# A change to a kernel

A Trainium2 kernel in Tile. Each change is traced through the code before it is run; then its result is given, and at the end why.

## The inputs

The reference program's inputs, by name, type and shape:

~~~text
x: float32 [64, 32, 256]
ctx_512: float32 [64, 257, 64]
L0_xattn_Wq: float32 [256, 256]
L0_xattn_Wkv_expand: float32 [512, 64]
L0_xattn_Wout: float32 [256, 256]
L0_attn_g_norm: float32 [256]
L0_attn_Wq: float32 [256, 2048]
L0_attn_Wkv: float32 [256, 256]
L0_attn_Wout: float32 [2048, 256]
L0_attn_g_out: float32 [256]
L0_ffn_Wr: float32 [16, 256]
L0_ffn_br: float32 [16]
L0_ffn_W1: float32 [1024, 256]
L0_ffn_W2: float32 [256, 1024]
L1_xattn_Wq: float32 [2048, 256]
L1_xattn_w_kc_q: float32 [16, 128, 192]
L1_xattn_w_kc_kv: float32 [16, 128, 64]
L1_xattn_W_qr: float32 [16, 192, 64]
L1_xattn_W_kr: float32 [16, 64, 64]
L1_xattn_Wo: float32 [256, 2048]
L1_attn_Wq: float32 [16, 256, 16]
L1_attn_bq: float32 [16, 16]
L1_attn_Wk: float32 [4, 256, 16]
L1_attn_bk: float32 [4, 16]
L1_attn_Wv: float32 [4, 256, 16]
L1_attn_bv: float32 [4, 16]
L1_ffn_router_w: float32 [256, 8]
L1_ffn_gate_w: float32 [8, 256, 512]
L1_ffn_up_w: float32 [8, 256, 512]
L1_ffn_down_w: float32 [8, 512, 256]
~~~

## The kernel

This version passes the check below. Parts that the changes do not touch are left out, as marked.

~~~python
from contextlib import ExitStack
import concourse.bass as bass
import concourse.tile as tile
from concourse import mybir
from concourse._compat import with_exitstack
F32 = mybir.dt.float32
AF = mybir.ActivationFunctionType
ALU = mybir.AluOpType
AX = mybir.AxisListType
PSUM = bass.MemoryType.PSUM
P = 128
B, S, D = 64, 32, 256
NT = B * S // P
NG = NT // 4
KC = D // P
NKV, DC = 257, 64
# ... lines 17 to 27 left out
V_GOUT, V_BR, V_BV, V_GN, V_BQ, V_BK = 0, 256, 272, 336, 338, 340
V_N = 342
def bc(ap, axis, n):
    shape = list(ap.shape)
    shape.insert(axis, n)
    return ap.unsqueeze(axis).to_broadcast(shape)
@with_exitstack
def perceiver_kernel(ctx: ExitStack, tc: tile.TileContext, a: dict, out: bass.AP):
    nc = tc.nc
    const = ctx.enter_context(tc.tile_pool(name="const", bufs=1))
    xtp = ctx.enter_context(tc.tile_pool(name="xtp", bufs=2))
    xnp = ctx.enter_context(tc.tile_pool(name="xnp", bufs=4))
    small = ctx.enter_context(tc.tile_pool(name="small", bufs=4))
    dram = ctx.enter_context(tc.tile_pool(name="dram", bufs=1, space=bass.MemoryType.DRAM))
# ... lines 42 to 44 left out
    wcp = wc.enter_context(tc.tile_pool(name="wcp", bufs=1, side="right"))
    wabp = wab.enter_context(tc.tile_pool(name="wabp", bufs=1, side="right"))
    wa = ExitStack()
    wap = wa.enter_context(tc.tile_pool(name="wap", bufs=1, side="right"))
    def weight(pool, name, shape):
        return pool.tile(shape, F32, name=name)
    def sm(name, shape):
        return small.tile(shape, F32, tag=name.split("_")[0], name=name)
    cst = const.tile([P, C_N], F32, name="cst")
    xf = [const.tile([P, DP], F32, tag=f"x{t}", name=f"x{t}") for t in range(NT)]
    xs = [x[:, :D] for x in xf]
    for t in range(4):
        nc.sync.dma_start(xs[t], a["x"][t * P : (t + 1) * P, :])
# ... lines 58 to 67 left out
    for o in range(KC):
        nc.sync.dma_start(
            a_kv[0:DC, o * P : (o + 1) * P].rearrange("p (r z) -> p r z", r=4),
# ... lines 71 to 74 left out
    def load_ctxa(g):
        src_ = a["ctxa"].rearrange("d (t c) -> d t c", c=P)[:, 4 * g : 4 * g + 4, :]
        nc.sync.dma_start(ctxa[0:DC, 4 * g : 4 * g + 4, :], src_)
        nc.sync.dma_start(ctxa[DC:P, 4 * g : 4 * g + 4, 0:64], src_[:, :, 64:P])
# ... lines 79 to 81 left out
    vec = const.tile([P, V_N], F32, name="vec")
    nc.sync.dma_start(vec, a["vecs"])
    for t in range(4, NT):
        nc.sync.dma_start(xs[t], a["x"][t * P : (t + 1) * P, :])
    for g in range(1, NG):
# ... lines 87 to 106 left out
    def rstd_of(mv, n, name, power=False):
        if power:
            rs = sm(f"lnr_{name}", [P, n])
            nc.gpsimd.tensor_scalar(rs, mv[:, :, 1], EPS, None, ALU.add)
            nc.gpsimd.tensor_tensor(rs, rs, mhalf[:, 0:n], ALU.pow)
            return rs
        ve = sm(f"lnv_{name}", [P, n])
        nc.vector.tensor_scalar_add(ve, mv[:, :, 1], EPS)
        sd = sm(f"lns_{name}", [P, n])
        nc.scalar.activation(sd, ve, AF.Sqrt)
        rs = sm(f"lnr_{name}", [P, n])
        nc.vector.reciprocal(rs, sd)
        return rs
    def stats(mv_slot, src, name):
        st = sm(f"lnb_{name}", [P, 6])
        nc.vector.bn_stats(st, src)
        nc.vector.bn_aggr(mv_slot, st)
    def ln_scale(mv, name, twice=False, power=False):
        rs = rstd_of(mv, 4, name, power)
        if twice:
            v2 = sm(f"lnw_{name}", [P, 4, 2])
            nc.vector.tensor_tensor(v2[:, :, 1], mv[:, :, 1], rs, ALU.mult)
            nc.vector.tensor_tensor(v2[:, :, 1], v2[:, :, 1], rs, ALU.mult)
            rs2 = rstd_of(v2, 4, f"{name}b", power)
            nc.vector.tensor_tensor(rs2, rs2, rs, ALU.mult)
            rs = rs2
        sh = sm(f"lnh_{name}", [P, 4])
        nc.vector.scalar_tensor_tensor(sh, mv[:, :, 0], -1.0, rs, ALU.mult, ALU.mult)
        return rs, sh
    def ln_out(x_, rs, sh, i, name, act=False):
        y = xnp.tile([P, D], F32, tag="xn", name=f"xn_{name}_{i}")
        if act:
            nc.scalar.activation(
                y, x_, AF.Identity, scale=rs[:, i : i + 1], bias=sh[:, i : i + 1]
            )
        else:
            nc.vector.scalar_tensor_tensor(
                y,
                x_,
                rs[:, i : i + 1],
                sh[:, i : i + 1].to_broadcast([P, D]),
                ALU.mult,
                ALU.add,
            )
        return y
    def ln_group(g, name, twice=False, act=False, power=False):
        mv = sm(f"lnm_{name}{g}", [P, 4, 2])
        for i in range(4):
# ... lines 155 to 160 stand in the diff
            tp = ps.tile([P, 512], F32, tag="mm", name=f"tp_{name}{g}_{k}")
            for i in range(4):
                nc.tensor.transpose(
                    tp[:, i * P : (i + 1) * P], xn[i][:, k * P : (k + 1) * P], ident
                )
            if gain is None:
                nc.scalar.copy(xT[:, k, :], tp)
            else:
                nc.scalar.activation(xT[:, k, :], tp, AF.Copy, scale=gain[:, k : k + 1])
        return xT
    def transposed_part(xn, xT, ps, k, name):
        tp = ps.tile([P, 512], F32, tag="mm", name=f"tp_{name}_{k}")
        for i in range(4):
            nc.tensor.transpose(tp[:, i * P : (i + 1) * P], xn[i][:, k * P : (k + 1) * P], ident)
        nc.scalar.copy(xT[:, k, :], tp)
    def softmax_rows(s_ps, t, work, name):
        s = work.tile([P, NH, S], F32, tag="s", name=f"s_{name}{t}")
        nc.vector.scalar_tensor_tensor(
            s.rearrange("p (r h) k -> p r (h k)", r=4),
            s_ps[:, :, :P],
            0.25,
            bc(caus4, 1, 4),
            ALU.mult,
            ALU.add,
        )
        mx = sm(f"mx_{name}{t}", [P, NH])
        nc.vector.tensor_reduce(mx, s, AX.X, ALU.max)
        nc.gpsimd.tensor_tensor(s, s, bc(mx, 2, S), ALU.subtract)
        return s
# ... lines 190 to 198 left out
    nc.vector.tensor_reduce(
        mask2, m8.rearrange("p (r w) -> p w r", r=4), AX.X, ALU.add
    )
    caus4 = const.tile([P, P], F32, name="caus4")
    nc.vector.tensor_copy(caus4.rearrange("p (h k) -> p h k", h=4), bc(caus, 1, 4))
# ... lines 204 to 210 left out
    def scores(s_ps, qT, kd, i):
        for o in range(KC):
            for j in range(4):
                for r in range(4):
                    rs = slice(32 * r, 32 * r + 32)
                    nc.tensor.matmul(
                        s_ps[j * S : (j + 1) * S, r, o * 64 : (o + 1) * 64],
                        qT[rs, o, i * P + j * S : i * P + (j + 1) * S],
                        kd[rs, o % kd.shape[1], 4 * i + j].rearrange("p w k -> p (w k)"),
                        start=True,
                        stop=True,
                        tile_position=(32 * r, 32 * j),
                    )
        return s_ps
    gn = vec[:, V_GN : V_GN + KC]
# ... lines 226 to 228 left out
    mbp = mbw.enter_context(tc.tile_pool(name="mbp", bufs=8))
    wb0 = ExitStack()
    kvp = wb0.enter_context(tc.tile_pool(name="wB0", bufs=2))
    def keys_norm(g):
        latT[g] = ln_group(g, "b", twice=True, act=True, power=g == 0)
    def keys_turn(g, ps):
        latT[g] = transposed(latT[g], ps, g, "b", gain=gn)
    def keys_of(g, ps, part):
        xT = latT[g]
        if part == 0:
            keys[g] = kvp.tile([P, 4, D], F32, tag="kv", name=f"kvb{g}"), sm(f"ssk_b{g}", [P, 4])
        kv, ssk = keys[g]
        for i in range(2 * part, 2 * part + 2):
            kv_ps = ps.tile([P, D], F32, tag="mm", name=f"kvp{g}_{i}")
# ... lines 243 to 251 left out
            junk = kvp.tile([P, P], F32, tag="junk", name=f"junkb{g}_{i}")
            nc.scalar.activation(junk, kv[:, i, :P], AF.Square, accum_out=ssk[:, i : i + 1])
        if part == 1:
            sk = sm(f"sk_b{g}", [P, 4])
            nc.scalar.activation(sk, ssk, AF.Sqrt, bias=keps, scale=1.0 / 16.0)
            rk = sm(f"rk_b{g}", [P, 4])
# ... lines 258 to 263 left out
        kT_ps = ps.tile([P, 512], F32, tag="mm", name=f"kTp{g}")
# ... lines 265 to 269 left out
    with tc.tile_pool(name="wA", bufs=2) as work, tc.tile_pool(
        name="psA", bufs=1, space=PSUM
    ) as ps1, tc.tile_pool(
        name="psA2", bufs=2, space=PSUM
    ) as ps2, tc.manual_schedule(
# ... lines 275 to 280 left out
    ):
# ... lines 282 to 290 left out
        nc.sync.dma_start(c_2, a["c_w2T"].rearrange("(f p) o -> p f o", p=P))
        c_r = const.tile([P, KC, 16], F32, name="c_r")
        nc.sync.dma_start(c_r, a["c_wrT"].rearrange("(k p) o -> p k o", p=P))
        feats, sc, vals, turned, ctxo = {}, {}, {}, {}, {}
        def group(g, part):
            if g >= NG:
                return
            if g not in feats:
                qT = work.tile([P, KC, 512], F32, tag="qT", name=f"qTa{g}")
                kd = work.tile([P, KC, 16, 2, S], F32, tag="kd", name=f"kda{g}")
# ... lines 301 to 308 stand in the diff
                if part == 1:
                    q_ps = ps2.tile([P, 512], F32, tag="mm", name=f"qa{g}_{o}")
                    for k in range(KC):
                        nc.tensor.matmul(
                            q_ps, a_q[:, k, osl], xT[:, k, :], start=(k == 0), stop=(k == KC - 1)
                        )
                    nc.scalar.copy(qT[:, o, :], q_ps)
                if part == 2:
                    k_ps = ps2.tile([P, 512], F32, tag="mm", name=f"ka{g}_{o}")
                    nc.tensor.matmul(
                        k_ps,
                        a_kv[0:DC, osl],
                        ctxa[0:DC, 4 * g : 4 * g + 4, :],
                        start=True,
                        stop=True,
                    )
                    for w in range(2):
                        nc.scalar.activation(
                            kd[:, o, :, w, :],
                            k_ps.rearrange("p (b k) -> p b k", b=16),
                            AF.Copy,
                            scale=mask2[:, w : w + 1],
                        )
        def score(t):
            g, i = divmod(t, 4)
            qT, kd, _ = feats[g]
            s_ps = ps1.tile([P, 4, 512], F32, tag="S", name=f"S_a{t}")
            scores(s_ps, qT, kd, i)
            sc[t] = softmax_rows(s_ps, t, work, "a")
        def power(t):
            nc.scalar.activation(sc[t], sc[t], AF.Exp)
        def share(t):
            s = sc[t]
            su = sm(f"su_a{t}", [P, NH])
            nc.vector.tensor_reduce(su, s, AX.X, ALU.add)
            ri = sm(f"ri_a{t}", [P, NH])
            nc.vector.reciprocal(ri, su)
            nc.gpsimd.tensor_tensor(s, s, bc(ri, 2, S), ALU.mult)
        def values(t):
            vd = vals[t] = work.tile([P, 4, 4, 4, NH], F32, tag="vd", name=f"vda{t}", bufs=3)
            v_ps = [ps2.tile([P, 512], F32, tag="mm", name=f"va{t}_{z}") for z in range(2)]
            for jj in range(2):
                for z in range(2):
                    zs = slice(64 * z, 64 * z + 64)
                    for r in range(4):
                        nc.tensor.matmul(
                            v_ps[z][32 * r : 32 * r + 32, jj * D : (jj + 1) * D],
# ... lines 356 to 361 left out
            for z in range(2):
                for jj in range(2):
                    nc.vector.tensor_tensor(
                        vd[:, 2 * z + jj],
                        v_ps[z][:, jj * D : (jj + 1) * D].rearrange(
                            "p (c h d) -> p c h d", c=4, h=4
                        ),
                        bc(bc(m4, 2, 16), 1, 4),
                        ALU.mult,
                    )
        def gather(t):
            pT, vd = turned.pop(t), vals.pop(t)
            o_ps = ps1.tile([P, KC, P], F32, tag="o", name=f"oa{t}")
# ... lines 375 to 384 left out
            oT = ctxo[t] = work.tile([P, KC, P], F32, tag="oT", name=f"oTa{t}")
            nc.scalar.copy(oT, o_ps)
        def project(t):
            oT = ctxo.pop(t)
            y_ps = ps1.tile([P, D], F32, tag="o", name=f"ya{t}")
            for k in range(KC):
                nc.tensor.matmul(
                    y_ps, oT[:, k, :], a_o[:, k, :], start=(k == 0), stop=(k == KC - 1)
                )
            nc.vector.tensor_add(xs[t], xs[t], y_ps)
# ... lines 395 to 408 stand in the diff
            12: [lambda: keys_of(0, ps2, 0)],
            13: [lambda: keys_of(0, ps2, 1)],
            15: [lambda: turn_keys(0, ps2)],
        }
        for t in range(NT + 2):
            if t + 1 < NT:
                score(t + 1)
            if t > 1:
                project(t - 2)
            if t + 1 < NT:
                values(t + 1)
            if t < NT:
                turned[t] = heads_on_partitions(sc.pop(t), ps1, t, work, "a")
            if t + 1 < NT:
# ... lines 423 to 429 stand in the diff
                step()
    wa.close()
    maskd = [dram.tile([16, 512], F32, name=f"maskd{g}") for g in range(NG)]
    choice = {}
    def choose_norm(g, act=True):
        choice[g] = ln_group(g, "r", act=act)
    def choose_turn(g, ps, work):
        xn = choice[g]
        xT = choice[g] = work.tile([P, KC, 512], F32, tag="xTr", name=f"xTr{g}", bufs=1)
        for k in range(KC):
            tp = ps.tile([P, 512], F32, tag="mm", name=f"tpr{g}_{k}")
# ... lines 441 to 446 left out
    def choose_blocks(g, ps, work):
        xT = choice[g]
        lg = work.tile([P, 4, 16], F32, tag="lg", name=f"lgc{g}", bufs=1)
        l_ps = ps.tile([P, 4, 16], F32, tag="mm", name=f"lpc{g}")
# ... lines 451 to 459 left out
        nc.vector.tensor_tensor(lg, l_ps, bc(vec[:, V_BR : V_BR + 16], 1, 4), ALU.add)
        mx = sm(f"mxc_{g}", [P, 4])
        nc.vector.tensor_reduce(mx, lg, AX.X, ALU.max)
        nc.vector.tensor_tensor(lg, lg, bc(mx, 2, 16), ALU.subtract)
        nc.scalar.activation(lg, lg, AF.Exp)
        su = sm(f"suc_{g}", [P, 4])
        nc.vector.tensor_reduce(su, lg, AX.X, ALU.add)
        ri = sm(f"ric_{g}", [P, 4])
        nc.vector.reciprocal(ri, su)
        nc.vector.tensor_tensor(lg, lg, bc(ri, 2, 16), ALU.mult)
        mask = work.tile([P, 4, 16], F32, tag="mask", name=f"maskc{g}", bufs=1)
        choice[g] = lg, mx, mask
    def choose_best(g, work, rounds):
        lg, mx, mask = choice[g]
        for r in rounds:
            nc.vector.tensor_reduce(mx, lg, AX.X, ALU.max)
            eq = work.tile([P, 4, 16], F32, tag="eq", name=f"eqc{g}_{r}", bufs=1)
            nc.vector.tensor_tensor(eq, lg, bc(mx, 2, 16), ALU.is_equal)
            nc.vector.tensor_tensor(eq, eq, bc(desc, 1, 4), ALU.mult)
            m2 = sm(f"m2c_{g}_{r}", [P, 4])
            nc.vector.tensor_reduce(m2, eq, AX.X, ALU.max)
            one = mask
            if r:
                one = work.tile([P, 4, 16], F32, tag="one", name=f"onec{g}_{r}", bufs=1)
            nc.vector.tensor_tensor(one, eq, bc(m2, 2, 16), ALU.is_equal)
            if r < 3:
                nc.vector.scalar_tensor_tensor(lg, one, -2.0, lg, ALU.mult, ALU.add)
            if r:
                nc.vector.tensor_add(mask, mask, one)
    def choose_store(g, ps, work):
        mask = choice.pop(g)[2]
        mT_ps = ps.tile([16, 512], F32, tag="mm", name=f"mTp{g}")
# ... lines 492 to 502 left out
    def hidden(g, f, xT, mb, h, ps, tag):
        h_ps = ps.tile([P, 512], F32, tag=tag, name=f"hp{g}_{f}")
# ... lines 505 to 514 left out
    def output(g, hs, i, ps, tag):
        y_ps = ps.tile([P, D], F32, tag=tag, name=f"yc{g}_{i}")
# ... lines 517 to 524 left out
        nc.vector.tensor_add(xs[4 * g + i], xs[4 * g + i], y_ps)
    RUNS = ((0, 0, 0, 0, 86), (0, 86, 1, 0, 42), (1, 0, 1, 42, 44), (1, 44, 2, 0, 84))
    LAST = 84
    ctd = dram.tile([DC, B, NKV], F32, name="ctd")
    nad = dram.tile([P, B, 2, DC], F32, name="nad")
    lkd = dram.tile([B, DC], F32, name="lkd")
# ... lines 531 to 534 left out
    for name, col in (("cosN", C_COSN), ("sinN", C_SINN)):
        tab = const.tile([P, 2, DC], F32, name=name)
        for c, p0, r, k0, n_k in RUNS:
            nc.sync.dma_start(
                tab[p0 : p0 + n_k, c, :],
                a["consts"][k0 : k0 + n_k, col + r * DC : col + (r + 1) * DC],
# ... lines 541 to 544 left out
    def fetch(t, work):
# ... lines 546 to 552 left out
        na = work.tile([P, 4, 2, DC], F32, tag="rna", name=f"rna{t}", bufs=1)
# ... lines 554 to 557 left out
    def rotate(t, work):
        ct, rt, na = fetched.pop(t)
        nt = work.tile([P, 4, 2, DC], F32, tag="rnt", name=f"rnt{t}", bufs=1)
        mul = nc.gpsimd.tensor_tensor
        mul(ct, ct, bc(cosT, 1, 2), ALU.mult)
        mul(rt, rt, bc(sinT, 1, 2), ALU.mult)
        mul(ct, ct, rt, ALU.add)
# ... lines 565 to 568 left out
        mul(nt[:, :, :, 0:32], na[:, :, :, 32:64], bc(sinN[:, :, 0:32], 1, 4), ALU.mult)
        mul(nt[:, :, :, 32:64], na[:, :, :, 0:32], bc(sinN[:, :, 32:64], 1, 4), ALU.mult)
        mul(na, na, bc(cosN, 1, 4), ALU.mult)
        mul(na, na, nt, ALU.add)
        nc.sync.dma_start(nad[:, 4 * t : 4 * t + 4], na)
    with tc.tile_pool(name="wB", bufs=2) as work, tc.tile_pool(
        name="psB", bufs=1, space=PSUM
    ) as ps1, tc.tile_pool(name="psB2", bufs=2, space=PSUM) as ps2, tc.manual_schedule(
# ... lines 577 to 582 left out
    ):
        def rotate_last():
            lk, lsw, lco, lsi = (
                work.tile([B, DC], F32, name=f"last{z}", bufs=1) for z in range(4)
# ... lines 587 to 591 left out
            for tab, col in ((lco, C_COSN), (lsi, C_SINN)):
                nc.sync.dma_start(
                    tab,
                    a["consts"][LAST : LAST + 1, col + 2 * DC : col + 3 * DC].to_broadcast([B, DC]),
# ... lines 596 to 598 left out
            nc.gpsimd.tensor_tensor(lk, lk, lsw, ALU.add)
# ... lines 600 to 605 left out
        def query_part(n_):
# ... lines 607 to 609 left out
            if h2 == 0:
                queries[pair] = work.tile([P, NH, 256], F32, tag="qT", name=f"qTb{pair}")
            qT = queries[pair]
            xT = latT[pair // 2]
            c0 = 256 * (pair % 2)
            q_ps = ps2.tile([P, 2, 256], F32, tag="mm", name=f"qb{pair}_{h2}")
# ... lines 616 to 626 left out
            nc.scalar.copy(qT[:, hsl, :], q_ps)
# ... lines 628 to 636 left out
        def similar(t):
            g, i = divmod(t, 4)
            kT = keys[g][0]
            qT, q2 = queries[t // 2], squares.pop(t)
            s_ps = ps1.tile([P, 512], F32, tag="S", name=f"Sb{t}")
            ss_ps = ps1.tile([P, 512], F32, tag="W", name=f"ssb{t}", bufs=4)
            for j in range(4):
                c0 = (t % 2) * P + j * S
                nc.tensor.matmul(
                    s_ps[j * S : (j + 1) * S, :],
                    kT[:, i * P + j * S : i * P + (j + 1) * S],
                    qT[:, :, c0 : c0 + S],
# ... lines 649 to 660 left out
            nc.scalar.activation(rq, ss_ps, AF.Sqrt, bias=qeps, scale=1.0 / 16.0)
            sims[t] = s_ps, rq
        def scale(t):
            s_ps, rq = sims[t]
            nc.vector.reciprocal(rq, rq)
            pT = sims[t] = work.tile([P, 512], F32, tag="pT", name=f"pTb{t}")
            nc.vector.tensor_tensor(pT, s_ps, rq, ALU.mult)
        def power(t):
            nc.scalar.activation(sims[t], sims[t], AF.Exp)
        def share(t):
            pT = sims[t]
            den = ps1.tile([P, 512], F32, tag="W", name=f"denb{t}", bufs=4)
            nc.tensor.matmul(den, blk, pT, start=True, stop=True)
            rd = work.tile([P, 512], F32, tag="rq", name=f"rdb{t}")
            nc.vector.reciprocal(rd, den)
            nc.vector.tensor_tensor(pT, pT, rd, ALU.mult)
        def gather(t):
            g, i = divmod(t, 4)
            kv, pT = keys[g][1], sims.pop(t)
            oT = ctxo[t] = work.tile([P, NH, P], F32, tag="oT", name=f"oTb{t}", bufs=1)
            av = [ps1.tile([P, 512], F32, tag="W", name=f"avb{t}_{j}", bufs=4) for j in range(4)]
# ... lines 682 to 691 left out
        def project(t):
            oT = ctxo.pop(t)
            y_ps = outs[t] = ps1.tile([P, D], F32, tag="y", name=f"yb{t}")
# ... lines 695 to 698 left out
        def norm_stats(t):
            mv = sm(f"lnm_bo{t}", [P, 1, 2])
            stats(mv[:, 0, :], outs[t], f"bo{t}")
            ve = sm(f"lnv_bo{t}", [P, 1])
            nc.vector.tensor_scalar_add(ve, mv[:, :, 1], EPS)
            sd = sm(f"lns_bo{t}", [P, 1])
            nc.scalar.activation(sd, ve, AF.Sqrt)
            outs[t] = outs[t], mv, sd
        def norm_out(t):
            y_ps, mv, sd = outs.pop(t)
            rs = sm(f"lnr_bo{t}", [P, 1])
# ... lines 710 to 712 left out
            nc.gpsimd.tensor_tensor(yn, yn, vec[:, V_GOUT : V_GOUT + D], ALU.mult)
            nc.gpsimd.tensor_tensor(xs[t], xs[t], yn, ALU.add)
        AHEAD = 10
# ... lines 716 to 721 left out
        steps = {}
        def at(slot, place, fn):
            steps.setdefault((slot, place), []).append(fn)
        for g in range(1, NG):
# ... lines 726 to 731 left out
        for g in range(NG - 1):
# ... lines 733 to 739 left out
        def ff_late():
            for fn in late:
                fn()
# ... lines 743 to 745 left out
        def ff_hidden(f):
            if f == 0:
                ff["h"] = work.tile([P, 8, 512], F32, tag="qT", name="hc0")
# ... lines 749 to 751 left out
        def spread(g):
            mb = []
            for f in range(8):
                mb.append(mbp.tile([P, 512], F32, tag="mb", name=f"mb{g}_{f}"))
# ... lines 756 to 759 left out
        at(11, 5, lambda: ff.update(xn=ln_group(0, "c", act=True)))
        at(12, 2, ff_begin)
        for f, (slot, place) in enumerate(
            ((13, 2), (13, 3), (14, 0), (14, 1), (14, 2), (14, 3), (15, 0), (15, 1))
        ):
            at(slot, place, lambda f=f: ff_hidden(f))
        for i, (slot, place) in enumerate(((15, 2), (15, 3), (16, 0), (16, 1))):
            at(slot, place, lambda i=i: ff_output(i))
        at(15, 5, lambda: ff.update(xn1=ln_group(1, "c", act=True)))
        at(16, 2, lambda: ff.update(xT1=transposed(ff["xn1"], ps2, 1, "c")))
        for t in range(NT + 1):
            parts = [AHEAD + 4 * t + z for z in range(4)]
            def place(z):
                if z < 4:
                    query_part(parts[z])
                for step in steps.get((t, z), ()):
# ... lines 776 to 787 left out
            if t < NT:
                power(t)
# ... lines 790 to 794 left out
            if t < NT:
                share(t)
# ... lines 797 to 807 left out
        for step in steps.get((NT + 1, 2), ()):
# ... lines 809 to 812 left out
    wdp = wd.enter_context(tc.tile_pool(name="wdp", bufs=1, side="right"))
    wd1 = ExitStack()
    w1 = wd1.enter_context(tc.tile_pool(name="wD1", bufs=1))
    with tc.tile_pool(name="wC", bufs=2) as work, tc.tile_pool(
        name="psC", bufs=2, space=PSUM
    ) as ps2, tc.manual_schedule(
        engines={mybir.EngineType.PE, mybir.EngineType.Activation}
    ):
# ... lines 821 to 826 left out
        d_kr = weight(wdp, "d_kr", [DC, NH, DC])
        nc.sync.dma_start(d_kr, a["d_kr"])
        d_rt = []
        for z in range(2):
            d_rt.append(weight(wdp, f"d_rt{z}", [DC, 8, 192]))
            nc.sync.dma_start(d_rt[z], a["d_rt"][:, 8 * z : 8 * z + 8, :])
        d_c = weight(wdp, "d_c", [P, NH, DC])
        nc.sync.dma_start(d_c, a["d_c"])
        m = w1.tile([P, KC, NH * DC], F32, name="d_m")
        n = w1.tile([P, NH // 2, D], F32, name="d_n")
        t1 = w1.tile([P, 2, NH, DC], F32, tag="t1", name="d_t1")[0:96]
        t2 = work.tile([P, NH, DC], F32, name="d_t2", bufs=1)
        zs, lkb, lkT = d_q[:, 0:8, :], d_q[:, 8, 0:P], d_q[:, 8, P:D]
        def chain_1(z, c):
            p_ps = ps2.tile([96, 8, DC], F32, tag="w", name=f"t1p{z}_{c}")
# ... lines 842 to 850 left out
        def chain_2(z):
            p_ps = ps2.tile([P, 8, DC], F32, tag="w", name=f"t2p{z}")
# ... lines 853 to 862 left out
        def chain_m(z, k):
            p_ps = ps2.tile([P, 8, DC], F32, tag="w", name=f"mp{z}_{k}")
# ... lines 865 to 886 left out
        def last_load():
            nc.vector.memset(lkb, 0.0)
            for hh in range(2):
                nc.sync.dma_start(lkb[hh * B : hh * B + B, hh * DC : hh * DC + DC], lkd)
# ... lines 891 to 916 left out
        def d_queries(gh, r2, ps, tag):
            xT = latT[gh // 2]
            c0 = 256 * (gh % 2)
            q_ps = ps.tile([P, 2, 256], F32, tag=tag, name=f"qd{gh}_{r2}")
# ... lines 921 to 941 left out
        rot0 = d_context(
            0, w1.tile([P, 4, NKV], F32, name="ct_d0"), w1.tile([P, 4, 2, DC], F32, name="na_d0")
        )
        for g in range(1, NG):
            hs = []
            for f in range(8):
                hs.append(work.tile([P, 512], F32, tag="h", name=f"hc{g}_{f}", bufs=9))
                hidden(g, f, xT, mb[f], hs[f], ps2, "h")()
            if g == 1:
                mb = spread(2)
                xn = ln_group(2, "c", power=True)
# ... lines 953 to 955 left out
            if g == 3:
                xn = ln_group(0, "d", power=True)
# ... lines 958 to 984 left out
    with mbw, wd1:
        wd.close()
        wc.close()
        wep = ctx.enter_context(tc.tile_pool(name="wep", bufs=1, side="right"))
        with tc.tile_pool(name="wD", bufs=2) as work, tc.tile_pool(
            name="psD", bufs=1, space=PSUM
        ) as ps1, tc.tile_pool(
            name="psD2", bufs=2, space=PSUM
        ) as ps2, tc.manual_schedule(engines={mybir.EngineType.PE}):
            we0 = ExitStack()
            e_w = we0.enter_context(tc.tile_pool(name="wE0", bufs=2, side="right"))
            feats = {}
            vd = [
                e_w.tile([P, 4, 4, 4, NH + 1], F32, name=f"vde{z}", bufs=1) for z in range(3)
            ]
            def e_values():
                for vd_ in vd:
                    nc.gpsimd.memset(vd_, 0.0)
# ... lines 1003 to 1013 stand in the diff
                    e_w.tile([P, 1, 16, 2, S], F32, tag="kd", name=f"kde{g}"),
                    xtp.tile([P, KC, 512], F32, tag="xT", name=f"xT_e{g}"),
                )
            def e_features(g, part, o, ps):
                qT, kd, xT = feats[g]
                if part == 2 and o > 0:
                    return
                q_ps = ps.tile([P, 512], F32, tag="mm", name=f"qe{g}_{o}_{part}")
                for k in range(KC):
                    nc.tensor.matmul(
                        q_ps,
                        (e_q if part == 1 else e_k)[:, k, o * P : (o + 1) * P],
                        xT[:, k, :],
                        start=(k == 0),
                        stop=(k == KC - 1),
                    )
                if part == 1:
                    nc.scalar.activation(
                        qT[:, o, :], q_ps, AF.Identity, bias=e_b[:, 0, o : o + 1]
                    )
                else:
                    for w in range(2):
                        nc.scalar.activation(
                            kd[:, o, :, w, :],
                            q_ps.rearrange("p (b k) -> p b k", b=16),
                            AF.Identity,
                            scale=mask2[:, w : w + 1],
                            bias=e_bk[:, o, w : w + 1],
                        )
# ... lines 1043 to 1053 left out
            nc.vector.tensor_reduce(of4, ident.rearrange("p (z k) -> p z k", k=4), AX.X, ALU.add)
            nc.vector.tensor_reduce(
                maskj, of4.rearrange("p (r j) -> p j r", r=4)[:, 0:4], AX.X, ALU.add
# ... lines 1057 to 1061 left out
            def last_part(t, o_ps):
# ... lines 1063 to 1073 left out
                nc.vector.tensor_tensor(
                    lastT[t], bc(o_ps[:, 1, 0:S], 1, 4), bc(maskj, 2, S), ALU.mult
                )
            def rotated(t):
                last_keys(t)
                rot[t] = d_context(
                    t,
                    work.tile([P, 4, NKV], F32, tag="ct", name=f"ct{t}", bufs=3),
                    work.tile([P, 4, 2, DC], F32, tag="na", name=f"na{t}", bufs=3),
                )
            def query_part(gh, r2):
                if r2 == 0:
                    queries[gh] = work.tile([P, 8, 8, S], F32, tag="qT", name=f"qTd{gh}")
                d_queries(gh, r2, ps1, "mm")
            def score(b):
                ct = rot[b // 4][0]
                qT = queries[b // 8]
                probs[b] = pb = work.tile([P, 2, 2, NKV], F32, tag="pp", name=f"pp{b}", bufs=3)
                for u in range(2):
                    s_ps = ps2.tile([P, 2, 512], F32, tag="S", name=f"Sd{b}_{u}")
                    for hh in range(2):
                        hs = slice(64 * hh, 64 * hh + 64)
                        nc.tensor.matmul(
                            s_ps[:, hh, :NKV],
                            qT[hs, b % 8, 4 * u : 4 * u + 4, :],
# ... lines 1099 to 1102 left out
                    nm = sm(f"nm_{b}_{u}", [P, 2])
                    nc.vector.tensor_reduce(nm, s_ps[:, :, :NKV], AX.X, ALU.max, negate=True)
                    pp = pb[:, u]
                    sd = sm(f"sd_{b}_{u}", [P, 2])
                    for hh in range(2):
                        nc.scalar.activation(
                            pp[:, hh, :],
                            s_ps[:, hh, :NKV],
                            AF.Exp,
                            bias=nm[:, hh : hh + 1],
                            accum_out=sd[:, hh : hh + 1],
                        )
                    rd = sm(f"rd_{b}_{u}", [P, 2])
                    nc.vector.reciprocal(rd, sd)
                    nc.vector.tensor_tensor(pp, pp, bc(rd, 2, NKV), ALU.mult)
# ... lines 1118 to 1124 left out
            def turn(b):
                pT = work.tile([P, 2, 512], F32, tag="pT", name=f"pTd{b}")
                for c in range(2):
                    pt = ps2.tile([P, 512], F32, tag="PT", name=f"pt{b}_{c}")
# ... lines 1129 to 1139 left out
                o_ps = ps1.tile([P, 2, 256], F32, tag="o", name=f"od{b}")
# ... lines 1141 to 1144 left out
            def gather(b):
# ... lines 1146 to 1148 left out
                na, (pT, o_ps) = rot[t][1], probsT.pop(b)
# ... lines 1150 to 1162 left out
            def project(t):
                co = ctxo.pop(t)
                y_ps = ps1.tile([P, D], F32, tag="mm", name=f"yd{t}")
# ... lines 1166 to 1169 left out
                nc.tensor.matmul(
                    y_ps,
                    lastT.pop(t).rearrange("p j q -> p (j q)"),
# ... lines 1173 to 1176 left out
                nc.vector.tensor_add(xs[t], xs[t], y_ps)
            last_keys(0)
            score(0)
            rotated(1)
            fetch(NT // 2, work)
            steps, lat = {}, {}
            for g in range(1, NG):
                b0 = 16 * (g - 1)
                steps[b0 + 1] = lambda g=g: lat.update({g: ln_group(g, "d", power=g == 3)})
                def half(k, g=g):
                    if k == 0:
                        latT[g] = xtp.tile([P, KC, 512], F32, tag="xT", name=f"xT_d{g}")
                    transposed_part(lat[g], latT[g], ps1, k, f"d{g}")
# ... lines 1190 to 1200 stand in the diff
                    if z < KC
                    else e_features(0, z // KC, z % KC, ps1)
                )
            for b in range(NB + 2):
                if b % 4 == 1 and b // 4 + 2 < NT:
                    rotated(b // 4 + 2)
                if b % 4 == 2 and b // 4 < NT // 2:
                    rotate(b // 4 + NT // 2, work)
                    if b // 4 + 1 < NT // 2:
                        fetch(b // 4 + 1 + NT // 2, work)
# ... lines 1211 to 1214 left out
                if b % 4 == 3 or b == NB - 2:
                    r0 = b // 4 * NE * P if b % 4 == 3 else NE * B * S
                    nc.sync.dma_start(
                        srt[r0 : r0 + NE * P].rearrange("(j p) c -> p j c", p=P), bc(pad, 1, NE)
                    )
                if b in steps:
                    steps[b]()
# ... lines 1222 to 1227 left out
                elif b == NB:
                    last_part(NT - 1, ps1.tile([P, 2, 256], F32, tag="o", name="odl"))
                if b == 40:
                    nc.gpsimd.tensor_tensor(e_bk, bc(e_b[:, 1], 2, 2), bc(mask2, 1, KC), ALU.mult)
                if b == 16:
# ... lines 1233 to 1256 left out
                    e_v = wep.tile([P, KC, DC], F32, name="e_v")
# ... lines 1258 to 1260 left out
    fwp = ctx.enter_context(tc.tile_pool(name="fwp", bufs=1))
# ... lines 1262 to 1270 left out
    w1 = ctx.enter_context(tc.tile_pool(name="wF1", bufs=1))
# ... lines 1272 to 1281 left out
    nc.vector.memset(one, 1.0)
    n128 = numbers("n128", [[P, NT]], 0, NT)
    ntile = numbers("ntile", [[P, NS]], 0, NS)
    token = numbers("token", [[P, NT]], 1, NT)
    base = numbers("base", [[B * S, NE]], 0, NE)
    oh = w1.tile([P, NT, NE], F32, name="oh")
    cum = w1.tile([P, NT + 1, NE], F32, name="cum")
    nc.vector.memset(cum[:, 0, :], 0.0)
    slots = w1.tile([P, NT], mybir.dt.uint32, name="slots")
    for t in range(NT):
# ... lines 1292 to 1298 stand in the diff
            mybir.EngineType.Activation,
        }
# ... lines 1301 to 1341 stand in the diff
                        nc.tensor.matmul(
                            v_ps[32 * r : 32 * r + 32, j, :],
                            feats[g][2][:, k, i * P + j * S : i * P + (j + 1) * S],
                            e_v[:, k, :],
                            start=(k == 0),
                            stop=(k == KC - 1),
                        )
            return v_ps
        def place_values(t, v_ps):
            for r in range(4):
                rs = slice(32 * r, 32 * r + 32)
                dst = vd[t % 3][rs].rearrange("p j c h d -> p (j c) h d")[:, :, r, :NH]
                src = v_ps[rs].rearrange("p j (c d) -> p (j c) d", c=4)
                if r == 0:
                    nc.vector.tensor_copy(dst, src)
                else:
                    nc.scalar.copy(dst, src)
        def gather(t):
            pT = turned.pop(t)
            o_ps = ps1.tile([P, NH, NH + 1], F32, tag="o", name=f"oe{t}")
# ... lines 1362 to 1370 left out
            ri = sm(f"ri_e{t}", [P, NH])
            nc.vector.reciprocal(ri, o_ps[:, :, NH])
            on = work.tile([P, D], F32, tag="on", name=f"one{t}", bufs=1)
            nc.vector.tensor_tensor(
                on.rearrange("p (h d) -> p h d", h=NH), o_ps[:, :, :NH], bc(ri, 2, 16), ALU.mult
            )
            nc.gpsimd.tensor_tensor(xs[t], xs[t], on, ALU.add)
        rows = {}
        sent = []
        def route_stats(t):
            g, i = divmod(t, 4)
            if i == 0:
                rows[g] = sm(f"lnf_{g}", [P, 4, 2])
            stats(rows[g][:, i, :], xs[t], f"f{t}")
        def route_norm(ts):
# ... lines 1386 to 1388 left out
            sc2 = sm(f"lnq_f{ts[0]}", [P, 4, 2])
# ... lines 1390 to 1395 left out
            for i, t in enumerate(ts):
                y = xnp.tile([P, D], F32, tag="xn", name=f"xn_f{t}")
                nc.scalar.activation(
                    y, xs[t], AF.Identity, scale=sc2[:, i, 0:1], bias=sc2[:, i, 1:2]
# ... lines 1400 to 1402 left out
        def route_turn(ts):
            xn = rows[ts]
            xT = rows[ts] = work.tile([P, KC, 512], F32, tag="xTf", name=f"xTf{ts[0]}", bufs=1)
            for k in range(KC):
                tp = ps2.tile([P, 512], F32, tag="mm", name=f"tpf{ts[0]}_{k}")
# ... lines 1408 to 1412 left out
        def route(ts):
            n_, t0 = len(ts), ts[0]
            xT = rows.pop(ts)
            l_ps = ps2.tile([P, n_, NE], F32, tag="mm", name=f"lpf{t0}")
# ... lines 1417 to 1425 left out
            rt = sm(f"rtf_{t0}", [P, n_, NE])
# ... lines 1427 to 1429 left out
            mx = sm(f"mxf_{t0}", [P, n_])
            nc.vector.tensor_reduce(mx, rt, AX.X, ALU.max)
            nc.vector.tensor_tensor(rt, rt, bc(mx, 2, NE), ALU.is_equal)
            nc.vector.tensor_tensor(rt, rt, bc(desc[:, 0:NE], 1, n_), ALU.mult)
            m2 = sm(f"m2f_{t0}", [P, n_])
            nc.vector.tensor_reduce(m2, rt, AX.X, ALU.max)
            nc.vector.tensor_tensor(
                oh[:, t0 : t0 + n_, :], rt, bc(m2, 2, NE), ALU.is_equal
# ... lines 1438 to 1441 left out
        def send(ts):
            n_ = len(ts)
            gs = slice(ts[0], ts[0] + n_)
            rank = ps2.tile([P, n_ * NE], F32, tag="mm", name=f"rank{ts[0]}")
# ... lines 1446 to 1451 left out
            sl = sm(f"slr_{ts[0]}", [P, n_, NE])
            nc.vector.tensor_tensor(
                sl, rank.rearrange("p (t e) -> p t e", e=NE), bc(base, 1, n_), ALU.add
            )
            nc.vector.tensor_tensor(sl, sl, oh[:, gs, :], ALU.mult)
            slf = sm(f"slf_{ts[0]}", [P, n_])
            nc.vector.tensor_reduce(slf, sl, AX.X, ALU.add)
# ... lines 1459 to 1469 left out
        def count():
            cnt = ps2.tile([P, NE], F32, tag="mm", name="cnt")
            nc.tensor.matmul(cnt, one, cum[:, NT, :], start=True, stop=True)
            n_t = w1.tile([P, NE, NT], F32, name="n_t")
            nc.vector.tensor_tensor(n_t, bc(cnt, 2, NT), bc(n128, 1, NE), ALU.is_gt)
            tiles = w1.tile([P, NE], F32, name="tiles")
            nc.vector.tensor_reduce(tiles, n_t, AX.X, ALU.add)
            nc.vector.tensor_scalar_mul(tiles, tiles, float(P))
            last = w1.tile([P, NE], F32, name="last")
            nc.vector.tensor_tensor_scan(last, one[:, 0:NE], tiles, 0.0, ALU.mult, ALU.add)
            L = NE - 1
            te = w1.tile([P, NS, L], F32, name="te")
            nc.vector.tensor_tensor(te, bc(ntile, 2, L), bc(last[:, 0:L], 1, NS), ALU.is_ge)
            tef = w1.tile([P, NS], F32, name="tef")
            nc.vector.tensor_reduce(tef, te, AX.X, ALU.add)
            nc.vector.tensor_tensor(te, te, bc(tiles[:, 0:L], 1, NS), ALU.mult)
            row = w1.tile([P, NS], F32, name="row")
            nc.vector.tensor_reduce(row, te, AX.X, ALU.add)
            nc.vector.tensor_sub(row, ntile, row)
            nc.vector.scalar_tensor_tensor(row, tef, float(B * S), row, ALU.mult, ALU.add)
# ... lines 1490 to 1497 left out
            for z, step in enumerate((route_norm, route_turn, route, send)):
                routing[4 * g + 5 + z] = [(step, tuple(range(4 * g, 4 * g + 4)))]
        most, rest = (12, 13, 14), (15,)
        routing[15].append((route_norm, most))
        routing[16] += [(route_turn, most), (route_norm, rest)]
        routing[17] = [
            (route, most), (route_turn, rest), (send, most), (route, rest), (send, rest)
        ]
        v_ps = {}
# ... lines 1507 to 1535 stand in the diff
            step(ts)
        rowi, tei = count()
    we0.close()
    with tc.tile_pool(name="wF", bufs=2) as work:
        landed = mybir.DependencyInfo(mybir.DependencyClass.Sync, mybir.DependencyReason.DATA)
        with tc.tile_pool(name="psF", bufs=2, space=PSUM) as ps2, tc.manual_schedule(
            engines={mybir.EngineType.PE}
        ):
            def fetch_rows(j):
# ... lines 1545 to 1549 left out
                xn = work.tile([P, D], F32, tag="xn", name=f"xns{j}")
                nc.vector.tensor_scalar(
                    xn, r[:, :D], r[:, D + 2 : D + 3], r[:, D + 3 : D + 4], ALU.mult, ALU.add
# ... lines 1553 to 1579 left out
            def down(j, r, ti, off, hT):
# ... lines 1581 to 1590 left out
                nc.vector.scalar_tensor_tensor(
                    o, y_ps, r[:, D + 1 : D + 2], r[:, :D], ALU.mult, ALU.add
# ... lines 1593 to 1603 left out
            for j in range(NS + 1):
# ... lines 1605 to 1619 left out
                if j > 0:
                    r, ti, _ = rows_of.pop(j - 1)
                    down(j - 1, r, ti, *made.pop(j - 1))
def _constants(np):
# ... lines 1624 to 1632 left out
    inv = f(1.0) / np.power(f(10000.0), np.arange(0, DC, 2, dtype=f) / f(DC), dtype=f)
# ... lines 1634 to 1636 left out
    sin[:, : DC // 2] *= -1
# ... lines 1638 to 1640 left out
    pad = np.zeros((1, DC), f)
# ... lines 1642 to 1648 left out
def kernel(**inputs):
# ... lines 1650 to 1659 left out
    vecs[:, V_BV : V_BV + DC] = i["L1_attn_bv"].reshape(1, DC)
# ... lines 1661 to 1663 left out
    ctxn = np.zeros((B, NKV + 1, DC), dt)
    ctxn[:, :NKV] = ctx
    arrays = {
# ... lines 1667 to 1670 left out
        "ctxa": ctx[:, :S, :].transpose(2, 0, 1).reshape(DC, B * S),
# ... lines 1672 to 1689 left out
        "e_wk": i["L1_attn_Wk"].transpose(1, 0, 2).reshape(D, DC),
        "e_wv": i["L1_attn_Wv"].transpose(1, 0, 2).reshape(D, DC),
# ... lines 1692 to 1706 left out
~~~

## The check

Each version is built for the chip and then run in the instruction-level simulator with its race detector on. The run must end, and the outputs must be finite and agree with the reference within bounds. A version can fail by a data race, a semaphore race, a deadlock, NaN or inf, wrong values, a read of memory that it has not written, or a refusal by the build. The simulator fills memory that was never written with NaN and refuses most reads of bytes that still belong to an earlier tile. Tile gives a tile its slot at its first write; tiles of one tag take their slots in the order in which the code first writes them, while other ready work may be reordered; a deadlock over slots is found when the kernel is built. The race detector takes semaphore waits and drains, with what follows from them, as order. Queue order serves between TensorE's matmuls and transposes, except in the row-tile case below; on another engine it does not order a compute instruction's write after an earlier compute instruction's read, whatever the distance. It also counts as data races, when nothing orders them, two engines on one PSUM bank and 32-partition quadrant, reads included; two matmuls from different row tiles of one tiling mode into one bank and quadrant; and two Pool instructions in which different Q7 cores both read or both write the same 16 partitions, the cores being counted from each operand's start partition. A wait on an engine's compute instruction covers its earlier compute instructions. Most reads of SBUF or PSUM bytes last written under another tensor's name are refused, padding included.

## Change 1, to the kernel above

~~~diff
--- before.py
+++ after.py
@@ -155,6 +155,19 @@
             stats(mv[:, i, :], xs[4 * g + i], f"{name}{g}_{i}")
         rs, sh = ln_scale(mv, f"{name}{g}", twice, power)
         return [ln_out(xs[4 * g + i], rs, sh, i, f"{name}{g}", act) for i in range(4)]
+    def norm(g, part, name, mvs, lat):
+        if g >= NG:
+            return
+        two = range(2 * (part % 2), 2 * (part % 2) + 2)
+        if part == 0:
+            mvs[g], lat[g] = sm(f"lnm_{name}{g}", [P, 4, 2]), []
+        if part < 2:
+            for i in two:
+                stats(mvs[g][:, i, :], xs[4 * g + i], f"{name}{g}_{i}")
+        else:
+            lat[g] += [ln_out(xs[4 * g + i], *mvs[g], i, f"{name}{g}") for i in two]
+        if part == 1:
+            mvs[g] = ln_scale(mvs[g], f"{name}{g}", power=True)
     def transposed(xn, ps, g, name, gain=None):
         xT = xtp.tile([P, KC, 512], F32, tag="xT", name=f"xT_{name}{g}")
         for k in range(KC):
@@ -301,8 +314,6 @@
                 feats[g] = [qT, kd, None]
             if part == 0:
                 feats[g][2] = transposed(lat.pop(g), ps2, g, "a")
-            if part == 3 and g + 1 < NG:
-                lat[g + 1] = ln_group(g + 1, "a", power=True)
             qT, kd, xT = feats[g]
             for o in range(KC):
                 osl = slice(o * P, (o + 1) * P)
@@ -395,14 +406,14 @@
         warm = ps2.tile([P, 256], F32, tag="mm", name="warm")
         for _ in range(18):
             nc.tensor.matmul(warm, pad[:, 0:P], pad[:, 0:256], start=True, stop=True)
-        lat = {0: ln_group(0, "a", power=True)}
+        lat, mvs = {0: ln_group(0, "a", power=True)}, {}
         for part in (0, 1, 2):
             group(0, part)
         score(0)
         values(0)
         power(0)
+        share(0)
         lat[1] = ln_group(1, "a", power=True)
-        share(0)
         first = {
             9: [lambda: keys_norm(0)],
             11: [lambda: keys_turn(0, ps2)],
@@ -423,7 +434,8 @@
                 power(t + 1)
             if 1 <= t <= NT:
                 gather(t - 1)
-            group(t // 4 + 1, t % 4)
+            group(t // 4 + 1, (2, 0, 1, 3)[t % 4])
+            norm(t // 4 + 2, t % 4, "a", mvs, lat)
             if t + 1 < NT:
                 share(t + 1)
             for step in first.get(t, ()):
@@ -1003,11 +1015,10 @@
                     nc.gpsimd.tensor_copy(
                         vd_.rearrange("p j c h d -> p (j c) h d")[:, :, :, NH], bc(m4, 1, 16)
                     )
-            def e_bias(g):
-                for t in range(4 * g, 4 * g + 4):
-                    x4 = xs[t].rearrange("p (c h d) -> p c h d", c=4, h=4)
-                    bv = vec[:, V_BV : V_BV + DC].rearrange("p (c d) -> p c d", c=4)
-                    nc.gpsimd.tensor_tensor(x4, x4, bc(bv, 2, 4), ALU.add)
+            def e_bias(t):
+                x4 = xs[t].rearrange("p (c h d) -> p c h d", c=4, h=4)
+                bv = vec[:, V_BV : V_BV + DC].rearrange("p (c d) -> p c d", c=4)
+                nc.gpsimd.tensor_tensor(x4, x4, bc(bv, 2, 4), ALU.add)
             def e_group_start(g):
                 feats[g] = (
                     e_w.tile([P, KC, 512], F32, tag="qT", name=f"qTe{g}"),
@@ -1190,11 +1201,11 @@
                 steps[b0 + 3] = lambda half=half: half(0)
                 steps[b0 + 7] = lambda half=half: half(1)
             steps[48] = lambda: lat.update(e=ln_group(0, "e", power=True))
-            steps[49] = lambda: e_bias(0)
+            steps[49] = lambda: [e_bias(t) for t in range(4)]
             steps[53] = e_values
             steps[50] = lambda: e_group_start(0)
             steps[61] = lambda: lat.update(e1=ln_group(1, "e", power=True))
-            steps[62] = lambda: e_bias(1)
+            steps[62] = lambda: [e_bias(t) for t in range(4, 8)]
             for z, b_ in enumerate((51, 55, 56, 58, 59)):
                 steps[b_] = lambda z=z: (
                     transposed_part(lat["e"], feats[0][2], ps1, z, "e0")
@@ -1292,7 +1303,7 @@
         nc.gpsimd.tensor_copy(xf[t][:, D : D + 1], token[:, t : t + 1])
     with tc.tile_pool(name="wE", bufs=2) as work, tc.tile_pool(
         name="psE", bufs=1, space=PSUM
-    ) as ps1, tc.tile_pool(name="psE2", bufs=2, space=PSUM) as ps2, tc.manual_schedule(
+    ) as ps1, tc.tile_pool(name="psE2", bufs=1, space=PSUM) as ps2, tc.manual_schedule(
         engines={
             mybir.EngineType.PE,
             mybir.EngineType.DVE,
@@ -1301,41 +1312,30 @@
     ):
         sc, turned, mvs = {}, {}, {}
         lat[1] = lat["e1"]
-        s_all = ps1.tile([P, 4, 512], F32, name="S_e")
         def group(g, part):
-            if g >= NG:
-                return
+            if g >= NG or part == 3:
+                return []
             if part == 0:
                 e_group_start(g)
-                for k in range(KC):
-                    transposed_part(lat.pop(g) if k else lat[g], feats[g][2], ps2, k, f"e{g}")
-            if part in (1, 2):
-                for o in range(KC):
-                    e_features(g, part, o, ps2)
-        def norm(g, part):
-            if g >= NG:
-                return
-            if part == 0:
-                mvs[g] = sm(f"lnm_e{g}", [P, 4, 2])
-            if part < 2:
-                for i in (2 * part, 2 * part + 1):
-                    stats(mvs[g][:, i, :], xs[4 * g + i], f"e{g}_{i}")
-            if part == 1:
-                mvs[g] = ln_scale(mvs[g], f"e{g}", power=True)
-            if part == 2:
-                lat[g] = [ln_out(xs[4 * g + i], *mvs[g], i, f"e{g}") for i in range(4)]
-            if part == 3:
-                e_bias(g)
+                return [
+                    lambda k=k: transposed_part(lat[g], feats[g][2], ps2, k, f"e{g}")
+                    for k in range(KC)
+                ]
+            return [lambda o=o: e_features(g, part, o, ps2) for o in range(KC)]
+        def bias(g, part):
+            for i in range(2 * part, 2 * part + 2):
+                e_bias(4 * g + i)
         def score(t):
             g, i = divmod(t, 4)
             qT, kd, xT = feats[g]
-            scores(s_all, qT, kd, i)
-            sc[t] = softmax_rows(s_all, t, work, "e")
+            s_ps = ps1.tile([P, 4, 512], F32, tag="S", name=f"S_e{t}")
+            scores(s_ps, qT, kd, i)
+            sc[t] = softmax_rows(s_ps, t, work, "e")
         def power(t):
             nc.scalar.activation(sc[t], sc[t], AF.Exp)
         def values(t):
             g, i = divmod(t, 4)
-            v_ps = s_all[:, t % 2, P : P + 4 * DC].rearrange("p (j d) -> p j d", j=4)
+            v_ps = ps1.tile([P, 4, DC], F32, tag="v", name=f"ve{t}")
             for j in range(4):
                 for k in range(KC):
                     for r in range(4):
@@ -1507,29 +1507,34 @@
         score(0)
         v_ps[0] = values(0)
         power(0)
-        group(1, 0)
-        group(1, 1)
+        for fn in group(1, 0) + group(1, 1):
+            fn()
         place_values(0, v_ps.pop(0))
         for t in range(NT + 1):
+            parts = group(t // 4 + 1, t % 4) if t > 1 else []
             if t + 1 < NT:
                 score(t + 1)
+            for fn in parts[:1]:
+                fn()
             if t > 0:
                 gather(t - 1)
+            for fn in parts[1:]:
+                fn()
             if t + 1 < NT:
                 v_ps[t + 1] = values(t + 1)
+            if t + 1 < NT:
+                power(t + 1)
             if t < NT:
                 turned[t] = heads_on_partitions(sc.pop(t), ps1, t, work, "e")
             if t + 1 < NT:
-                power(t + 1)
-            if t > 1:
-                group(t // 4 + 1, t % 4)
-            norm(t // 4 + 2, t % 4)
+                place_values(t + 1, v_ps.pop(t + 1))
             if t >= NT - 1:
                 route_stats(t - 1)
             for step, ts in routing.get(t, ()):
                 step(ts)
-            if t + 1 < NT:
-                place_values(t + 1, v_ps.pop(t + 1))
+            norm(t // 4 + 2, t % 4, "e", mvs, lat)
+            if t % 4 in (0, 3) and 0 < (t + 1) // 4 < NG - 1:
+                bias((t + 1) // 4 + 1, t % 4 == 0)
             if 0 < t < NT - 1:
                 route_stats(t - 1)
         for step, ts in routing[NT + 1]:
~~~

### Trace

1. Inventory, in diff order.
 - Hunk 1: new helper `norm`, with small tags `lnm`, `lnb`, `lnr`, `lnh` and pool tag `xn` (4 slots).
 - Hunk 2: `ln_group` leaves part 3 of the first phase's `group`.
 - Hunk 3: `mvs` is added, and `share(0)` moves before `ln_group(1)`.
 - Hunk 4: part order becomes (2, 0, 1, 3), and `norm` is called each trip.
 - Hunks 5 and 6: `e_bias` takes a tile instead of a group.
 - Hunk 7: psE2 goes from 2 slots to 1.
 - Hunk 8: `s_all` is replaced by tag `S` per tile and tag `v`; `group` returns closures; `bias` is new.
 - Hunk 9: the loop order of the last attention phase changes.

2. `norm` indices. NT = 64*32/128 = 16 and NG = 4. The call is `norm(t // 4 + 2, t % 4, ...)`.
 - t=0: g=2, part 0, stats of tiles 8 and 9.
 - t=1: part 1, `two` = range(2, 4), stats of tiles 10 and 11, then `ln_scale` over the complete `mvs`.
 - t=2: part 2, `two` = range(0, 2), outputs 8 and 9.
 - t=3: outputs 10 and 11.
 - t=4..7: the same for g=3. From t=8, `g >= NG` returns.

 All four slots of `mv` are written before `ln_scale` reads them. `mvs[g]` becomes the pair (rs, sh), which `*mvs[g]` unpacks in the order `ln_out` takes. The list in `lat[g]` comes out in order 0, 1, 2, 3.

3. First phase: does part 2 before part 0 read a missing tile? At t=0, `group(1, 2)` finds g not in `feats`, makes `[qT, kd, None]`, and sets `xT = None`. Part 2 uses only `a_kv`, `ctxa`, `kd` and `mask2`, so None is never indexed. At t=1 part 0 fills `feats[1][2]` from `lat.pop(1)`, made before the loop. At t=2 part 1 writes qT. `score(4)` runs at t=3, with kd and qT both complete. Middle trip: t=4 kd of g=2, t=5 transposes of `lat[2]` (made at t=2 and 3), t=6 qT, t=7 `score(8)`. The last group is 3: kd at t=8, turn at t=9, qT at t=10, `score(12)` at t=11.

4. First phase, slots. kd has 2 slots: kd of g=2 is first written at t=4, and kd of g=0 is last read by `score(3)` at t=2. The qT case is the same, with the write at t=6. For `xn`: `lat[1]` fills four slots and is turned at t=1; `lat[2]` is written at t=2 and 3 and turned at t=5; `lat[3]` is written at t=6 and 7 and turned at t=9. Could `keys_norm(0)` at t=9 demand four `xn` slots before that turn? `group` stands before `for step in first.get(t, ())`, so the transposes of `lat[3]` come first in code. xT_a3 is last read at t=10, before `keys_turn` at t=11. No circular wait arises.

5. Values in the first phase. Does `norm(2)` read tiles 8 to 11 at their right version? `project(t - 2)` first touches tile 8 at t=10, so stats and outputs up to t=3 see the loaded input. Tiles 12 to 15 are read by t=7, and `project(12)` is at t=14. Moving `share(0)` changes only issue order; its operands are `sc[0]`, already exponentiated.

6. PSUM of the last attention phase. S is [P, 4, 512] fp32, 8192 bytes or 4 banks. `v` is 4*64*4 = 1024 bytes, 1 bank. `o` is 16*17*4 = 1088 bytes, 1 bank. psE2 `mm` is now 1. The sum is 7, plus whatever `heads_on_partitions` takes from ps1. That helper is left out, but psA holds S (4), o (1) and mm (2) beside it, leaving it at most 1 bank there. The total is therefore 8, the bank count the Trainium skill gives for PSUM.

7. Does one `mm` slot deadlock? Its users are `transposed_part`, `e_features`, `tpf`, `lpf`, `rank` and `cnt`. The first two end with ScalarE reads in the same closure, before the next `mm` tile is first written. `route`, `send` and `count` allocate one tile each, with visible DVE reads of `rank` and `cnt`; some lines of `route` are left out, and nothing printed holds its tile across another. The order in code is a valid order for every wait.

8. `S` and `v` with one slot each. `score(t+1)` overwrites S after the single DVE read in `softmax_rows` of tile t, a trip earlier. `scores` writes columns 0 to 127 of each of 4 banks over all four quadrants, and only `s_ps[:, :, :P]` is read, so no unwritten byte is read. Row tile r writes only bank r, so two row tiles never meet in a bank. `values(t+1)` needs `v` free: `place_values(t)` ran in trip t-1, or before the loop for t=0. Within a quadrant, each j completes k=0 and k=1 before the next j starts. The Trainium skill's PSUM page says a first matmul clears the written bits of its whole bank in its quadrants, leaving data; the finished j columns therefore survive. DVE reads quadrant 0 and ScalarE quadrants 1 to 3, which do not collide; Tile's semaphores order PE against both.

9. New loop order. `parts` is empty for t=0 and 1, and the opening code runs `group(1, 0)` and `group(1, 1)`. At t=2, part 2 returns two closures; o=0 fills kd and o=1 returns at once, correct since kd has one chunk. At t=3 the list is empty, and `score(4)` and `values(4)` find qT, kd and xT ready. At t=4 `e_group_start(2)` makes tiles that reuse, from their first writes on, slots whose g=0 readers, `score(3)` and `values(3)`, were in trip 2. At t=12 and later `g >= NG` returns `[]`. The lambdas bind k and o by default and g by call, so no late binding occurs.

10. `power(t+1)` now precedes `heads_on_partitions` of tile t. It needs `score(t+1)` and its max and subtract, all earlier in the trip; `s` with 2 slots holds t and t+1 as needed. `place_values(t+1)` writes `vd[(t+1) % 3]`, whose last reader `gather(t-2)` was in trip t-1.

11. `xn` shared with routing. `route_norm` runs at t=5, 9 and 13, with the turn one trip later. At t=6 `route_turn` stands before `norm(3, 2)`, which then needs two slots, freed by that turn. `lat[2]` is turned at t=4, before `route_norm` at t=5; `lat[3]` is turned at t=8, before t=9. At t=15 three slots are taken after the turn at t=14. The order holds.

12. `bias` trips. t=3: (2, 0), tiles 8 and 9. t=4: (2, 1), tiles 10 and 11. t=7 and 8: tiles 12 to 15. t=0 gives 0 and t=11 gives 3, both excluded. Each tile is biased once, after its `ln_out` (trips 2, 3, 6, 7) and before `gather(8)` at t=9. In trip 3 `norm` precedes `bias`. Tiles 0 to 7 get theirs at steps 49 and 62. All operands are SBUF, legal for GpSimd.

13. Weighing. The riskiest new access is the first write of `xn` by `norm(3, 2)` at t=6 against the routing tiles; `route_turn` earlier in that trip closes it. Next is the single `v` bank, closed by `place_values` in the same trip. What remains open is the left-out helper bodies. The forecast is a pass.

Verdict before the run: it passes the check (chance of passing: 86 in 100).

### Result

The version passed the check. It also gave the right result on a Trainium2 chip.

## Why change 1 passed

A near version deadlocked:

~~~text
DeadlockException: Deadlock detected!
Tile xn_e3_0_10242 (needed by I-10243, InstTensorScalarPtr from kernel.py::143) is waiting for a slot of tag 'xn' of pool 'xnp' (bufs=4); all of that tag's slots are held by xn_f0_10120, xn_f1_10123, xn_f2_10126, xn_f3_10129.
Tile tpf0_1_10257 (needed by I-10258, InstMatmult from kernel.py::1409) is waiting for a slot of tag 'mm' of pool 'psE2' (bufs=1); all of that tag's slots are held by tpf0_0_10251.
If the tiles on a line above must be live at the same time, raise bufs= for their tag or give some of them another tag.
  line 1708, in kernel: with tile.TileContext(nc) as tc:
~~~

From that version to this one:

~~~diff
--- before.py
+++ after.py
@@ -1527,7 +1527,4 @@
             if t < NT:
                 turned[t] = heads_on_partitions(sc.pop(t), ps1, t, work, "e")
-            norm(t // 4 + 2, t % 4, "e", mvs, lat)
-            if t % 4 in (0, 3) and 0 < (t + 1) // 4 < NG - 1:
-                bias((t + 1) // 4 + 1, t % 4 == 0)
             if t + 1 < NT:
                 place_values(t + 1, v_ps.pop(t + 1))
@@ -1536,4 +1533,7 @@
             for step, ts in routing.get(t, ()):
                 step(ts)
+            norm(t // 4 + 2, t % 4, "e", mvs, lat)
+            if t % 4 in (0, 3) and 0 < (t + 1) // 4 < NG - 1:
+                bias((t + 1) // 4 + 1, t % 4 == 0)
             if 0 < t < NT - 1:
                 route_stats(t - 1)
~~~

The change could most easily have broken at t=6, over tag `xn` of pool `xnp` (4 slots). At t=5 `route_norm` fills all four with `xn_f0` to `xn_f3`, and only `route_turn`, in the routing steps of t=6, reads them. In the same trip `norm(3, 2)` needs two `xn` slots through `ln_out`, whose `nc.vector.scalar_tensor_tensor` is in DVE's queue. DVE is among the `manual_schedule` engines of this pool block, so its code order holds.

In this version `for step, ts in routing.get(t, ()): step(ts)` stands before `norm(t // 4 + 2, t % 4, "e", mvs, lat)`, so the transposes that free the slots come first.

The near version had `norm` ahead of those steps. Its message shows `xn_e3_0` waiting while `xn_f0` to `xn_f3` hold every slot, and `tpf0_1` waiting for the single psE2 `mm` slot held by `tpf0_0`. The reader of `tpf0_0` is not printed; it is likely held up behind `xn_e3_0`, which closes the circle. The slot limits come from the code and the message; that slots go out at first write comes from the stated check.

The two hunks of the near diff move only these calls, with `bias`.

The trace in hindsight. Step 11 decided it: "At t=6 `route_turn` stands before `norm(3, 2)`" is the very order that the near version lacked, and step 13 names that access as the riskiest. Recounting the routing trips (5 and 6, 9 and 10, 13 and 14), the `bias` trips (3, 4, 7, 8), the `vd` reuse and the bank total agrees with the code. Some steps rested on left-out lines, among them step 6 on what `heads_on_partitions` takes from ps1, and step 7 on who reads the `tpf` tiles before the single `mm` slot is reused. The simulator pass settles that this order builds without a deadlock and that the space fits; the chip run gave the right result.

To carry over. When a producer is moved within a loop on an engine kept in code order, and it shares a tag's slots with another stage, find the trip where that stage holds all of them and check that its freeing reader stands earlier in the code, or at least is not held up by anything behind the producer. Include the PSUM slot that the freeing reader itself needs, here one `mm` slot.
